# A change to a kernel

A Trainium2 kernel in Tile for eight cores. Each change is traced through the code before it is run; then its result is given, and at the end why.

## The inputs

From the reference program:

~~~python
kernel_name = 'mk_xattn_ffn_d1_seqx_r4_9c4b88'
~~~

The reference program's inputs, by name, type and shape, before any split over the cores:

~~~text
x: bfloat16 [2, 1024, 256]
ctx_1024: bfloat16 [2, 77, 256]
L0_xattn_q_w: bfloat16 [256, 256]
L0_xattn_q_b: bfloat16 [256]
L0_xattn_kv_w: bfloat16 [512, 256]
L0_xattn_kv_b: bfloat16 [512]
L0_xattn_qn_w: bfloat16 [16]
L0_xattn_qn_b: bfloat16 [16]
L0_xattn_kn_w: bfloat16 [16]
L0_xattn_kn_b: bfloat16 [16]
L0_xattn_out_w: bfloat16 [256, 256]
L0_xattn_out_b: bfloat16 [256]
L0_ffn_gate_w: bfloat16 [256, 8]
L0_ffn_w1: bfloat16 [8, 256, 1024]
L0_ffn_b1: bfloat16 [8, 1024]
L0_ffn_w2: bfloat16 [8, 1024, 256]
L0_ffn_b2: bfloat16 [8, 256]
~~~

## The kernel

This version passes the check below.

~~~python
import numpy as np
import ml_dtypes
import concourse.bass as bass
import concourse.tile as tile
from concourse import mybir
from concourse.dve_ops import TENSOR_SCALAR_MUL_SAT as COPY
from concourse.libnrt import get_dma_mask_from_physical
from concourse.replica_groups import PhysicalAddress, logical_to_physical_core_id
BF = mybir.dt.bfloat16
F16 = mybir.dt.float16
F32 = mybir.dt.float32
U32 = mybir.dt.uint32
I32 = mybir.dt.int32
AF = mybir.ActivationFunctionType
ALU = mybir.AluOpType
AX = mybir.AxisListType
ENG = mybir.EngineType
H, HD, S2, D, F, E = 16, 16, 77, 256, 1024, 8
NF = F // 128
NS = 512
CAP = 256
WHY = "top-2 picks of 256 tokens: a count is in 1..256 after the clamp, an offset in 0..512"
def input_shard_spec():
    return {
        "x": ("core_a", ("core_b", "hbm"), None),
        "ctx_1024": ("core_a", None, None),
    }
def _consts():
    ident = np.eye(128, dtype=np.float32)
    g = np.arange(128) // HD
    cmat = ident - (g[:, None] == g[None, :]) / HD
    i = np.arange(128)
    utri = (i[:, None] < i[None, :]).astype(np.float32)
    mask = g[:, None] == np.arange(8)[None, :]
    early = np.concatenate([ident, cmat], 1).astype(ml_dtypes.bfloat16)
    late = np.concatenate([utri, mask], 1).astype(ml_dtypes.bfloat16)
    return early, late
def _rope():
    inv = 1.0 / 10000.0 ** (np.arange(0, HD, 2, dtype=np.float64) / HD)
    tab = np.zeros((8, 128, 2, 2, HD), np.float32)
    for r in range(8):
        pos = (r % 4) * 256 + 2 * np.arange(128)[:, None] + np.arange(2)[None]
        ang = (pos[..., None].astype(np.float32) * inv.astype(np.float32)).astype(np.float64)
        tab[r, :, 0, :, 0::2] = tab[r, :, 0, :, 1::2] = np.cos(ang) * 0.25
        tab[r, :, 1, :, 0::2] = -np.sin(ang) * 0.25
        tab[r, :, 1, :, 1::2] = np.sin(ang) * 0.25
    return tab.reshape(8 * 128, 4 * HD)
def kernel(tc, ins, outs):
    nc = tc.nc
    ins = {k: v[tuple(slice(None) for _ in v.shape)] for k, v in ins.items()}
    out = outs[0][:, :, :]
    early_np, late_np = _consts()
    early_d = nc.inline_tensor(early_np, name="c_early")
    late_d = nc.inline_tensor(late_np, name="c_late")
    rope_d = nc.inline_tensor(_rope(), name="c_rope")
    pre = "L0_xattn_"
    with (
        tc.tile_pool(name="w", bufs=1) as W,
        tc.tile_pool(name="wk", bufs=2) as K,
        tc.tile_pool(name="ps", bufs=5, space=bass.MemoryType.PSUM) as P,
    ):
        x = W.tile([128, 2, D], BF, name="x")
        ctx = W.tile([S2, D], BF, name="ctx")
        kvw = W.tile([128, 4, D], BF, name="kvw")
        qw = W.tile([128, 2, D], BF, name="qw")
        ow = W.tile([128, 2, D], BF, name="ow")
        ce = W.tile([128, 256], BF, name="ce")
        cl = W.tile([128, 128 + 8], BF, name="cl")
        iota = W.tile([128, NS], F16, name="iota")
        rope = W.tile([128, 2, 2, HD], F32, name="rope")
        nrow = W.tile([1, 4, HD], BF, name="nrow")
        qb = W.tile([128, 2], BF, name="qb")
        kvb = W.tile([128, 2], BF, name="kvb")
        obc = W.tile([128, 2], BF, name="obc")
        vb = W.tile([1, D], BF, name="vb")
        ob = W.tile([1, D], BF, name="ob")
        gw = W.tile([128, 2, E], BF, name="gw")
        b1r = W.tile([128, 128], BF, name="b1r")
        b2 = W.tile([E, D], BF, name="b2")
        w1 = [W.tile([128, 2, F], BF, name=f"w1_{e}") for e in range(E)]
        w2 = [W.tile([128, NF, D], BF, name=f"w2_{e}") for e in range(E)]
        col = lambda ap: ap.rearrange("(o p) -> p o", p=128)
        nc.gpsimd.memset(b1r[:], 0.0)
        with tc.manual_schedule(engines={ENG.SP, ENG.Pool, ENG.Activation}):
            nc.scalar.preload_act_table_set("natural_log_exp_and_others")
            nc.sync.dma_start(out=x[:], in_=ins["x"][0].rearrange("(p t) d -> p t d", t=2))
            nc.scalar.dma_start(out=ce[:], in_=early_d[:, :])
            nc.sync.dma_start(out=qw[:], in_=ins[pre + "q_w"].rearrange("(o p) d -> p o d", p=128))
            nc.scalar.dma_start(out=ctx[:], in_=ins["ctx_1024"][0])
            nc.sync.dma_start(out=qb[:], in_=col(ins[pre + "q_b"]), allow_slow_non_contiguous=True)
            nc.scalar.dma_start(out=kvb[:], in_=col(ins[pre + "kv_b"][0:D]), allow_slow_non_contiguous=True)
            nc.sync.dma_start(out=kvw[:], in_=ins[pre + "kv_w"].rearrange("(o p) d -> p o d", p=128))
            for i, n in enumerate(("qn_w", "qn_b", "kn_w", "kn_b")):
                nc.gpsimd.dma_start(out=nrow[:, (i + 2) % 4, :], in_=ins[pre + n].unsqueeze(0))
            pid = nc.sync.partition_id()
            nc.sync.dma_start(out=rope[:], in_=rope_d[bass.ds(pid * 128, 128), :].rearrange("p (a t d) -> p a t d", a=2, t=2))
            nc.sync.dma_start(out=cl[:], in_=late_d[:, :])
            nc.sync.dma_start(out=ow[:], in_=ins[pre + "out_w"].rearrange("(o p) d -> p o d", p=128))
            nc.sync.dma_start(out=gw[:], in_=ins["L0_ffn_gate_w"].rearrange("(o p) e -> p o e", p=128))
            nc.gpsimd.dma_start(out=vb[:], in_=ins[pre + "kv_b"][D:].unsqueeze(0))
            nc.gpsimd.dma_start(out=ob[:], in_=ins[pre + "out_b"].unsqueeze(0))
            nc.gpsimd.dma_start(out=obc[:], in_=col(ins[pre + "out_b"]), allow_slow_non_contiguous=True)
            nc.sync.dma_start(out=w1[0][:], in_=ins["L0_ffn_w1"][0].rearrange("(o p) f -> p o f", p=128))
            nc.sync.dma_start(out=w2[0][:], in_=ins["L0_ffn_w2"][0].rearrange("(o p) d -> p o d", p=128))
            nc.sync.dma_start(out=b1r[0 : E * NF, :], in_=ins["L0_ffn_b1"].rearrange("e (k p) -> (e k) p", p=128))
            nc.sync.dma_start(out=b2[:], in_=ins["L0_ffn_b2"][:, :])
            for e in range(1, E):
                nc.sync.dma_start(out=w1[e][:], in_=ins["L0_ffn_w1"][e].rearrange("(o p) f -> p o f", p=128))
                nc.sync.dma_start(out=w2[e][:], in_=ins["L0_ffn_w2"][e].rearrange("(o p) d -> p o d", p=128))
        ident, cmat = ce[:, 0:128], ce[:, 128:256]
        utri = cl[:, 0:128]
        kmask = W.tile([128, 8, S2], BF, name="kmask")
        R2 = range(2)
        def bank(shape, dt=F32, tag="p", bufs=None, name="pt"):
            return P.tile(shape, dt, tag=tag, name=name, **({"bufs": bufs} if bufs else {}))
        hv = lambda ap: ap.rearrange("p (h d) -> p h d", h=H)
        def rstd(dst, src, epscol, scale=1.0):
            nc.scalar.activation(out=dst, in_=src, func=AF.Ln, bias=epscol, scale=scale)
            nc.scalar.activation(out=dst, in_=dst, func=AF.Exp, scale=-0.5)
        def hilo(dst, src):
            nc.gpsimd.tensor_copy(out=dst[..., 0, :], in_=src)
            nc.gpsimd.tensor_tensor(out=dst[..., 1, :], in0=src, in1=dst[..., 0, :], op=ALU.subtract)
        ones = W.tile([128, 128], BF, name="ones")
        c256 = W.tile([128, 128], BF, name="c256")
        eps = W.tile([128, 2], F32, name="eps")
        kpad = W.tile([S2, H, 32], BF, name="kpad")
        vaug = W.tile([S2, H, 17], BF, name="vaug")
        qpad = [W.tile([128, H, 32], BF, name=f"qpad{t}") for t in R2]
        sel = W.tile([128, 2, E, CAP], BF, name="sel")
        yT = [W.tile([128, NS + CAP], BF, name=f"yT{h}") for h in range(2)]
        landing = W.tile([128, 8, 2, D], BF, name="landing")
        iota8 = W.tile([128, E], U32, name="iota8")
        clamp = W.tile([1, 2, E], F32, name="clamp")
        xn = W.tile([128, 2, D], BF, name="xn")
        mv1 = W.tile([128, 2, 2], F32, name="mv1")
        rs1 = W.tile([128, 2], F32, name="rs1")
        qwT = W.tile([128, 2, D], BF, name="qwT")
        owT = W.tile([128, 2, D], BF, name="owT")
        kwT = W.tile([128, 2, D], BF, name="kwT")
        vwT = W.tile([128, 2, D], BF, name="vwT")
        ctxT = W.tile([128, 2, S2], BF, name="ctxT")
        xnT = [W.tile([128, 2, 128], BF, name=f"xnT{t}") for t in R2]
        xT = [W.tile([128, 2, 128], BF, name=f"xT{t}") for t in R2]
        nw = W.tile([128, 4, HD], BF, name="nw")
        qbr = W.tile([1, D], BF, name="qbr")
        kbr = W.tile([1, D], BF, name="kbr")
        def wT(src, dst, rhs, eng):
            ps = bank([128, 2, 2, 128])
            for ch in R2:
                for o in R2:
                    nc.tensor.matmul(ps[:, ch, o, :], lhsT=src[:, o, ch * 128 : ch * 128 + 128], rhs=rhs, start=True, stop=True)
            eng(out=dst[:], in_=ps[:].rearrange("p c o n -> p c (o n)"))
        def tr2(src, dst, eng):
            ps = bank([128, 2, 128], BF)
            for ch in R2:
                nc.tensor.transpose(ps[:, ch, :], src(ch), ident)
            eng(out=dst[:], in_=ps[:])
        junk = W.tile([128, 512], BF, name="junk")
        vcopy, acopy = nc.vector.tensor_copy, nc.scalar.copy
        nc.gpsimd.memset(sel[:, 0, :, 128:], 0.0)
        nc.gpsimd.iota(iota[:], pattern=[[1, NS]], base=1, channel_multiplier=0, allow_small_or_imprecise_dtypes=True)
        nc.gpsimd.iota(iota8[:], pattern=[[1, E]], base=0, channel_multiplier=0)
        with tc.manual_schedule(engines={ENG.PE, ENG.DVE, ENG.Activation, ENG.Pool}):
            nc.vector.memset(ones[:], 1.0)
            nc.vector.memset(junk[:], 0.0)
            nc.vector.memset(eps[:, 0:1], 1e-5)
            nc.vector.memset(eps[:, 1:2], 1e-6)
            nc.vector.memset(c256[:], 1.0 / D)
            nc.vector.memset(clamp[:, 0, :], 1.0)
            nc.vector.memset(clamp[:, 1, :], 0.0)
            nc.vector.memset(kpad[:], 0.0)
            nc.vector.memset(kpad[:, :, 16:17], -1.0)
            nc.vector.memset(vaug[:], 1.0)
            nc.vector.memset(qpad[0][:], 0.0)
            nc.vector.memset(qpad[1][:], 0.0)
            acc = [bank([128, 512], tag="acc", bufs=2, name=f"acc{t}") for t in R2]
            accd = [acc[t][:, 0:D] for t in R2]
            spare = bank([128, 512], tag="ga", bufs=1, name="spare")
            def warm(n, cols=256):
                for _ in range(n):
                    nc.tensor.matmul(spare[:, 0:cols], lhsT=ones[:], rhs=junk[:, 0:cols], start=True, stop=True)
            warm(7, 512)
            for t in R2:
                st = K.tile([128, 6], F32, name="st")
                nc.vector.bn_stats(out=st[:], in_=x[:, t, :])
                nc.vector.bn_aggr(out=mv1[:, t, :], in_=st[:])
                rstd(rs1[:, t : t + 1], mv1[:, t, 1:2], eps[:, 0:1])
            for t in R2:
                nc.vector.tensor_scalar(out=xn[:, t, :], in0=x[:, t, :], scalar1=mv1[:, t, 0:1], scalar2=rs1[:, t : t + 1], op0=ALU.subtract, op1=ALU.mult)
            wT(qw, qwT, cmat, acopy)
            ps = bank([128, 2, S2 + 1], BF)
            for ch in R2:
                nc.tensor.transpose(ps[:, ch, 0:S2], ctx[:, ch * 128 : ch * 128 + 128], ident[0:S2, 0:S2])
            acopy(out=ctxT[:], in_=ps[:, :, 0:S2])
            def centred_row(b, dst):
                ps = bank([1, D])
                for o in R2:
                    nc.tensor.matmul(ps[:, o * 128 : o * 128 + 128], lhsT=b[:, o : o + 1], rhs=cmat, start=True, stop=True)
                acopy(out=dst[:], in_=ps[:])
            centred_row(qb, qbr)
            tr2(lambda ch: xn[:, 0, ch * 128 : ch * 128 + 128], xnT[0], vcopy)
            tr2(lambda ch: xn[:, 1, ch * 128 : ch * 128 + 128], xnT[1], vcopy)
            qps = []
            for t in R2:
                q = bank([128, D])
                qps.append(q)
                for ch in R2:
                    nc.tensor.matmul(q[:], lhsT=xnT[t][:, ch, :], rhs=qwT[:, ch, :], start=ch == 0, stop=False)
                nc.tensor.matmul(q[:], lhsT=ones[0:1, :], rhs=qbr[:], start=False, stop=True)
            sq = [W.tile([128, D], F32, name=f"q{t}sq") for t in R2]
            ksq = W.tile([S2, D], F32, name="ksq")
            qm = W.tile([128, 2, H], F32, name="qm")
            qr = W.tile([128, 2, H], F32, name="qr")
            km = W.tile([S2, H], F32, name="km")
            kr = W.tile([S2, H], F32, name="kr")
            qsb = [W.tile([128, H, HD], BF, name=f"qsb{t}") for t in R2]
            qsw = [W.tile([128, H, HD], BF, name=f"qsw{t}") for t in R2]
            def square(dst, src):
                nc.scalar.activation(out=dst[:], in_=src, func=AF.Square)
            def headsum(dst, src):
                nc.vector.reduce_sum(out=dst, in_=src[:].rearrange("p (h d) -> p h d", h=H), axis=AX.X)
            def swapped(t, s):
                q4 = qps[t][:].rearrange("p (h i two) -> p h i two", h=H, two=2)
                s4 = qsw[t][:].rearrange("p h (i two) -> p h i two", two=2)
                acopy(out=s4[:, :, :, s], in_=q4[:, :, :, 1 - s])
            square(sq[0], qps[0][:])
            square(sq[1], qps[1][:])
            headsum(qm[:, 0, :], sq[0])
            wT(kvw[:, 0:2], kwT, cmat, vcopy)
            centred_row(kvb, kbr)
            nps = bank([128, 4, HD])
            nc.tensor.matmul(nps[:], lhsT=ones[0:1, :], rhs=nrow[:], start=True, stop=True)
            vcopy(out=nw[:], in_=nps[:])
            headsum(qm[:, 1, :], sq[1])
            acopy(out=qsb[0][:], in_=hv(qps[0][:]))
            swapped(0, 0)
            swapped(0, 1)
            warm(2, 512)
            kps = bank([S2, D])
            for ch in R2:
                nc.tensor.matmul(kps[:], lhsT=ctxT[:, ch, :], rhs=kwT[:, ch, :], start=ch == 0, stop=False)
            nc.tensor.matmul(kps[:], lhsT=ones[0:1, 0:S2], rhs=kbr[:], start=False, stop=True)
            square(ksq, kps[:])
            acopy(out=qsb[1][:], in_=hv(qps[1][:]))
            nc.scalar.activation(out=qr[:], in_=qm[:], func=AF.Ln, bias=eps[:, 1:2], scale=1.0 / HD)
            swapped(1, 0)
            for t in R2:
                nc.tensor.matmul(accd[t], lhsT=ident, rhs=x[:, t, :], start=True, stop=False, skip_group_check=True)
            ghl = W.tile([128, 2, 2, E], BF, name="ghl")
            Ghl = W.tile([128, 2, 2, E], BF, name="Ghl")
            obg = W.tile([1, 2, E], BF, name="obg")
            gwc = W.tile([128, 2, E], F32, name="gwc")
            Gf = W.tile([128, 2, E], F32, name="Gf")
            obf = W.tile([1, E], F32, name="obf")
            gmb = W.tile([128, E], F32, name="gmb")
            warm(5, 512)
            gmean = bank([128, E])
            for ch in R2:
                nc.tensor.matmul(gmean[:], lhsT=c256[:], rhs=gw[:, ch, :], start=ch == 0, stop=ch == 1)
            tabA = W.tile([128, 2, HD], BF, name="tabA")
            tabB = W.tile([128, 2, HD], BF, name="tabB")
            tabR = W.tile([128, 2, HD], BF, name="tabR")
            tmpR = W.tile([128, 2, HD], F32, name="tmpR")
            tmpS = W.tile([128, 2, HD], F32, name="tmpS")
            nsw = W.tile([128, 2, HD], BF, name="nsw")
            bc = lambda ap: ap.unsqueeze(1).to_broadcast([128, 2, HD])
            cos, sin = rope[:, 0], rope[:, 1]
            nc.gpsimd.tensor_copy(out=kmask[:], in_=cl[:, 128:136].unsqueeze(2).to_broadcast([128, 8, S2]))
            nc.gpsimd.tensor_tensor(out=tabA[:], in0=cos, in1=bc(nw[:, 2, :]), op=ALU.mult)
            for s in R2:
                nc.gpsimd.tensor_copy(out=nsw[:, :, s::2], in_=nw[:, 2:4, 1 - s :: 2])
            nc.gpsimd.tensor_tensor(out=tabB[:], in0=sin, in1=bc(nsw[:, 0, :]), op=ALU.mult)
            nc.gpsimd.tensor_tensor(out=tmpR[:], in0=cos, in1=bc(nw[:, 3, :]), op=ALU.mult)
            nc.gpsimd.tensor_tensor(out=tmpS[:], in0=sin, in1=bc(nsw[:, 1, :]), op=ALU.mult)
            nc.gpsimd.tensor_tensor(out=tabR[:], in0=tmpR[:], in1=tmpS[:], op=ALU.add)
            kt = W.tile([S2, H, HD], BF, name="kt")
            kc = W.tile([S2, H, HD], BF, name="kc")
            hk = lambda ap: ap.unsqueeze(1).to_broadcast([S2, H, HD])
            hb = lambda ap: ap.unsqueeze(1).to_broadcast([128, H, HD])
            qc = [W.tile([128, H, HD], BF, name=f"qc{t}") for t in R2]
            t1 = [W.tile([128, H, HD], BF, name=f"t1{t}") for t in R2]
            t2 = [W.tile([128, H, HD], BF, name=f"t2{t}") for t in R2]
            def q_mults(t, eng):
                eng.tensor_tensor(out=t1[t][:], in0=qsb[t][:], in1=hb(tabA[:, t, :]), op=ALU.mult)
                if t == 0:
                    headsum(km[:], ksq)
                eng.tensor_tensor(out=t2[t][:], in0=qsw[t][:], in1=hb(tabB[:, t, :]), op=ALU.mult)
            def q_scaled(t):
                nc.vector.tensor_add(out=t1[t][:], in0=t1[t][:], in1=t2[t][:])
                nc.vector.tensor_tensor(out=t1[t][:], in0=t1[t][:], in1=qr[:, t, :].unsqueeze(2).to_broadcast([128, H, HD]), op=ALU.mult)
            def q_out(t):
                nc.vector.tensor_tensor(out=qc[t][:], in0=t1[t][:], in1=hb(tabR[:, t, :]), op=ALU.add)
            q_mults(0, nc.vector)
            nc.scalar.activation(out=kr[:], in_=km[:], func=AF.Ln, bias=eps[0:S2, 1:2], scale=1.0 / HD)
            nc.scalar.activation(out=qr[:], in_=qr[:], func=AF.Exp, scale=-0.5)
            nc.scalar.activation(out=kr[:], in_=kr[:], func=AF.Exp, scale=-0.5)
            swapped(1, 1)
            q_mults(1, nc.gpsimd)
            acopy(out=gmb[:], in_=gmean[:])
            tr2(lambda ch: x[:, 0, ch * 128 : ch * 128 + 128], xT[0], acopy)
            tr2(lambda ch: x[:, 1, ch * 128 : ch * 128 + 128], xT[1], acopy)
            warm(2, 512)
            q_scaled(0)
            nc.vector.tensor_tensor(out=kt[:], in0=hv(kps[:]), in1=kr[:].unsqueeze(2).to_broadcast([S2, H, HD]), op=ALU.mult)
            q_out(0)
            nc.vector.tensor_tensor(out=kt[:], in0=kt[:], in1=hk(nw[0:S2, 0, :]), op=ALU.mult)
            nc.vector.tensor_add(out=t1[1][:], in0=t1[1][:], in1=t2[1][:])
            nc.vector.tensor_tensor(out=kc[:], in0=kt[:], in1=hk(nw[0:S2, 1, :]), op=ALU.add)
            nc.vector.tensor_tensor(out=t1[1][:], in0=t1[1][:], in1=qr[:, 1, :].unsqueeze(2).to_broadcast([128, H, HD]), op=ALU.mult)
            nc.gpsimd.tensor_copy(out=kpad[:, :, 0:HD], in_=kc[:])
            kT = W.tile([128, 2, S2], BF, name="kT")
            kbd = [W.tile([128, 8, S2], BF, name=f"kbd{hh}") for hh in R2]
            kTp = W.tile([128, 4, S2], BF, name="kTp")
            ps = bank([128, 2, S2 + 1], BF)
            for hh in R2:
                nc.tensor.transpose(ps[:, hh, 0:S2], kc[:, 8 * hh : 8 * hh + 8, :], ident[0:S2, 0:S2])
            acopy(out=kT[:], in_=ps[:, :, 0:S2])
            nc.gpsimd.tensor_tensor(out=kbd[1][:], in0=kmask[:], in1=kT[:, 1, :].unsqueeze(1).to_broadcast([128, 8, S2]), op=ALU.mult)
            nc.vector.tensor_tensor(out=kbd[0][:], in0=kmask[:], in1=kT[:, 0, :].unsqueeze(1).to_broadcast([128, 8, S2]), op=ALU.mult)
            qT = [W.tile([128, 2, 128], BF, name=f"qT{t}") for t in R2]
            tr2(lambda ch: qc[0][:, 8 * ch : 8 * ch + 8, :], qT[0], acopy)
            q_out(1)
            for t in R2:
                nc.gpsimd.tensor_copy(out=qpad[t][:, :, 0:HD], in_=qc[t][:])
            nc.gpsimd.tensor_tensor(out=gwc[:], in0=gw[:], in1=gmb[:].unsqueeze(1).to_broadcast([128, 2, E]), op=ALU.subtract)
            hilo(ghl, gwc[:])
            ps = bank([128, 4, S2 + 1], BF)
            for hg in range(4):
                nc.tensor.transpose(ps[:, hg, 0:S2], kpad[:, 4 * hg : 4 * hg + 4, :], ident[0:S2, 0:S2])
            acopy(out=kTp[:], in_=ps[:, :, 0:S2])
            warm(2)
            def maxima(t, hqs):
                for hq in hqs:
                    hh, h0 = hq // 2, (hq % 2) * 4
                    s1 = bank([128, 4, S2])
                    nc.tensor.matmul(s1[:], lhsT=qT[t][:, hh, :], rhs=kbd[hh][:, h0 : h0 + 4, :], start=True, stop=True)
                    nc.vector.reduce_max(out=qpad[t][:, 4 * hq : 4 * hq + 4, HD : HD + 1], in_=s1[:], axis=AX.X)
            qTp = [W.tile([128, 4, 128], BF, name=f"qTp{t}") for t in R2]
            pT = [W.tile([S2, 4, 4, 128], BF, name=f"pT{t}") for t in R2]
            def qpadT(t, eng):
                ps = bank([128, 4, 128], BF)
                for hg in range(4):
                    nc.tensor.transpose(ps[:, hg, :], qpad[t][:, 4 * hg : 4 * hg + 4, :], ident)
                eng(out=qTp[t][:], in_=ps[:])
            def scores(t, gs):
                sT = [bank([S2, 4, 128], name="sT") for _ in gs]
                for hg in range(4):
                    for g, b in zip(gs, sT):
                        nc.tensor.matmul(b[:, hg, :], lhsT=kTp[32 * g : 32 * g + 32, hg, :], rhs=qTp[t][32 * g : 32 * g + 32, hg, :], start=True, stop=True)
                for g, b in zip(gs, sT):
                    nc.scalar.activation(out=pT[t][:, g], in_=b[:], func=AF.Exp)
            oT = [W.tile([128, 2, 128], BF, name=f"oT{t}") for t in R2]
            on = [W.tile([128, H, HD], BF, name=f"on{t}") for t in R2]
            def values(t, o, g):
                for hg in range(4):
                    h = 4 * hg + g
                    nc.tensor.matmul(o[:, h, :], lhsT=pT[t][:, g, hg, :], rhs=vaug[:, h, :], start=True, stop=True)
            def normalise(t, o):
                ors = K.tile([128, H], F32, name="ors")
                nc.vector.reciprocal(out=ors[:], in_=o[:, :, 16])
                nc.vector.tensor_tensor(out=on[t][:], in0=o[:, :, 0:HD], in1=ors[:].unsqueeze(2).to_broadcast([128, H, HD]), op=ALU.mult)
            wT(kvw[:, 2:4], vwT, ident, acopy)
            maxima(0, range(2))
            tr2(lambda ch: qc[1][:, 8 * ch : 8 * ch + 8, :], qT[1], acopy)
            warm(1)
            vps = bank([S2, D])
            for ch in R2:
                nc.tensor.matmul(vps[:], lhsT=ctxT[:, ch, :], rhs=vwT[:, ch, :], start=ch == 0, stop=False)
            nc.tensor.matmul(vps[:], lhsT=ones[0:1, 0:S2], rhs=vb[:], start=False, stop=True)
            acopy(out=vaug[:, :, 0:HD], in_=hv(vps[:]))
            maxima(0, range(2, 4))
            wT(ow, owT, ident, acopy)
            maxima(1, range(1))
            warm(1)
            qpadT(0, acopy)
            maxima(1, range(1, 3))
            gps = bank([128, 3, E])
            for c in R2:
                for i in range(4):
                    nc.tensor.matmul(gps[:, c, :], lhsT=ow[:, i // 2, c * 128 : c * 128 + 128], rhs=ghl[:, i // 2, i % 2, :], start=i == 0, stop=i == 3)
            for i in range(4):
                nc.tensor.matmul(gps[0:1, 2, :], lhsT=obc[:, i // 2 : i // 2 + 1], rhs=ghl[:, i // 2, i % 2, :], start=i == 0, stop=i == 3)
            b1p = bank([128, 128], BF)
            nc.tensor.transpose(b1p[:], b1r[:], ident)
            b1c = W.tile([128, E * NF], F32, name="b1c")
            acopy(out=Gf[:], in_=gps[:, 0:2, :])
            acopy(out=obf[:], in_=gps[0:1, 2, :])
            acopy(out=b1c[:], in_=b1p[:, 0 : E * NF])
            hilo(Ghl, Gf[:])
            hilo(obg, obf[:])
            warm(2)
            maxima(1, range(3, 4))
            scores(0, (0, 1))
            warm(2)
            qpadT(1, vcopy)
            warm(1)
            scores(0, (2, 3))
            warm(2)
            scores(1, (0, 1))
            warm(2)
            o0 = bank([128, H, 17])
            for g in range(4):
                values(0, o0, g)
            normalise(0, o0)
            warm(2)
            scores(1, (2, 3))
            warm(2)
            lg = bank([128, 2, E], name="lg")
            for t in R2:
                for i in range(4):
                    nc.tensor.matmul(lg[:, t, :], lhsT=xT[t][:, i // 2, :], rhs=ghl[:, i // 2, i % 2, :], start=t == 0 and i == 0, stop=False, skip_group_check=True)
            tr2(lambda ch: on[0][:, 8 * ch : 8 * ch + 8, :], oT[0], vcopy)
            for t in R2:
                for i in R2:
                    nc.tensor.matmul(lg[:, t, :], lhsT=ones[0:1, :], rhs=obg[:, i, :], start=False, stop=False, skip_group_check=True)
                nc.tensor.matmul(accd[t], lhsT=ones[0:1, :], rhs=ob[:], start=False, stop=False, skip_group_check=True)
            def project(t):
                for ch in R2:
                    nc.tensor.matmul(accd[t], lhsT=oT[t][:, ch, :], rhs=owT[:, ch, :], start=False, stop=ch == 1, skip_group_check=True)
                for i in range(4):
                    nc.tensor.matmul(lg[:, t, :], lhsT=oT[t][:, i // 2, :], rhs=Ghl[:, i // 2, i % 2, :], start=False, stop=i == 3, skip_group_check=True)
            project(0)
            cm = W.tile([128, 2, 2, 2, E], BF, name="cm")
            mm = W.tile([128, 2, E], BF, name="mm")
            top = W.tile([128, 2, 8], F32, name="top")
            tix = W.tile([128, 2, 8], U32, name="tix")
            dl = W.tile([128, 2], F32, name="dl")
            mv2 = W.tile([128, 2, 2], F32, name="mv2")
            rs2 = W.tile([128, 2], F32, name="rs2")
            xn2 = W.tile([128, 2, D], BF, name="xn2")
            g12 = W.tile([128, 2, 2], F32, name="g12")
            ge = W.tile([128, 2], F32, name="ge")
            nm = W.tile([128, 2], F32, name="nm")
            cst = {eng: [getattr(nc, eng).to_reg(v) for v in vs] for eng, vs in (("tensor", (1,)), ("scalar", (1, CAP, 2)), ("vector", (1, CAP, 2)))}
            slot = W.tile([128, 2, E], F32, name="slot")
            ints = W.tile([1, 2, E], I32, name="ints")
            i8 = iota8[:].unsqueeze(1).to_broadcast([128, 2, E])
            cnt = bank([1, 2, E])
            pos = bank([128, 3, E])
            def pick(e):
                for t in R2:
                    w = CAP if t else 128
                    nc.vector.tensor_scalar(out=sel[:, t, e, 0:w], in0=iota[:, 0:w], scalar1=slot[:, t, e : e + 1], scalar2=None, op0=ALU.is_equal)
            def choose(t, mid=lambda: None):
                nc.vector.max(out=top[:, t, :], in_=lg[:, t, :])
                mid()
                nc.vector.max_index(out=tix[:, t, :], in_max=top[:, t, :], in_values=lg[:, t, :])
                tb = tix[:, t, 0:2].unsqueeze(2).to_broadcast([128, 2, E])
                nc.vector.tensor_tensor(out=cm[:, t, :, 0, :], in0=i8, in1=tb, op=ALU.is_equal)
                nc.vector.tensor_tensor(out=cm[:, t, :, 1, :], in0=i8, in1=tb, op=ALU.is_gt)
                nc.vector.tensor_add(out=mm[:, t], in0=cm[:, t, 0, 0, :], in1=cm[:, t, 1, 0, :])
            def count(t):
                for i in R2:
                    nc.tensor.matmul(pos[:, t, :], lhsT=utri, rhs=cm[:, t, i, 0, :], start=t + i == 0, stop=False, skip_group_check=True)
                if t:
                    for i in R2:
                        nc.tensor.matmul(pos[:, 1, :], lhsT=ones[:], rhs=cm[:, 0, i, 0, :], start=False, stop=i == 1, skip_group_check=True)
                for i in R2:
                    nc.tensor.matmul(cnt[:], lhsT=ones[:, 0:1], rhs=cm[:, t, i], start=t + i == 0, stop=t + i == 2)
            def slots(t):
                nc.vector.scalar_tensor_tensor(out=slot[:, t, :], in0=pos[:, t, :], scalar=1.0, in1=mm[:, t, :], op0=ALU.add, op1=ALU.mult)
            st2 = [W.tile([128, 6], F32, name=f"st2{t}") for t in R2]
            def stats(t):
                nc.vector.bn_aggr(out=mv2[:, t, :], in_=st2[t][:])
                rstd(rs2[:, t : t + 1], mv2[:, t, 1:2], eps[:, 0:1])
            def apply(t):
                nc.vector.scalar_tensor_tensor(out=nm[:, t : t + 1], in0=mv2[:, t, 0:1], scalar=-1.0, in1=rs2[:, t : t + 1], op0=ALU.mult, op1=ALU.mult)
                nc.scalar.activation(out=xn2[:, t, :], in_=accd[t], func=AF.Identity, scale=rs2[:, t : t + 1], bias=nm[:, t : t + 1])
            o1 = bank([128, H, 17])
            for g in range(4):
                values(1, o1, g)
            nc.vector.bn_stats(out=st2[0][:], in_=accd[0])
            normalise(1, o1)
            warm(5)
            tr2(lambda ch: on[1][:, 8 * ch : 8 * ch + 8, :], oT[1], acopy)
            warm(2)
            choose(0, lambda: stats(0))
            apply(0)
            project(1)
            warm(1)
            count(0)
            warm(4)
            nc.vector.bn_stats(out=st2[1][:], in_=accd[1])
            choose(1, lambda: stats(1))
            slots(0)
            count(1)
            for u in range(4):
                nc.tensor.matmul(pos[:, 2, :], lhsT=ones[:], rhs=cm[:, u // 2, u % 2, 1, :], start=False, stop=u == 3, skip_group_check=True)
            ups = [bank([128, 2, CAP], name=f"up{b}") for b in range(4)]
            def clear(b):
                nc.tensor.matmul(ups[b][:], lhsT=ones[:], rhs=junk[:], start=True, stop=False, skip_group_check=True)
            warm(1)
            clear(0)
            clear(1)
            apply(1)
            nc.scalar.preload_act_table_set("gelu_and_others")
            nc.vector.tensor_tensor(out=ints[:], in0=cnt[:], in1=clamp[:], op=ALU.max)
            slots(1)
            pick(0)
            psum = W.tile([128, 3, E], F32, name="psum")
            nc.vector.tensor_scalar(out=psum[:], in0=pos[:], scalar1=0.5, scalar2=None, op0=ALU.add)
            def load(eng, ap, hi):
                _, vals = nc.values_load_multi_w_load_instructions(ap, engines=[eng], min_val=0, max_val=hi, skip_runtime_bounds_check_because=WHY)
                return vals
            iv = ints[:].rearrange("p a e -> p (a e)")
            pe_n = load(ENG.PE, iv[:, 0:E], CAP)
            dve_n = load(ENG.DVE, iv[:, 0:E], CAP)
            act_n = load(ENG.Activation, iv[:, 0:E], CAP)
            pick(1)
            hT = [W.tile([128, NF, CAP], BF, name=f"hT{i}") for i in R2]
            xg = [W.tile([128, 2, CAP], BF, name=f"xg{i}") for i in range(3)]
            s_ev = [tc.alloc_semaphore(f"s_ev{h}") for h in R2]
            sg = W.tile([128, 2, NS], BF, name="sg")
            sgT = W.tile([128, 4, 2, 128], BF, name="sgT")
            def shapes(e):
                r1, r2 = nc.tensor.shape_register(2 * e), nc.tensor.shape_register(2 * e + 1)
                c1, = cst["tensor"]
                one = (c1, c1)
                nc.tensor.move_shape([r1, r2], [[(c1, pe_n[e]), one, one, one], [(0, pe_n[e]), one, one, one]])
                ra, rb = nc.scalar.shape_register(2 * e), nc.scalar.shape_register(2 * e + 1)
                c1, cap, c2 = cst["scalar"]
                one = (c1, c1)
                nc.scalar.move_shape([ra, rb], [[(c1, act_n[e]), (cap, c2), one, one], [(0, act_n[e]), (c1, c2), one, one]])
                rv, rh = nc.vector.shape_register(2 * e), nc.vector.shape_register(2 * e + 1)
                c1, cap, c2 = cst["vector"]
                one = (c1, c1)
                nc.vector.move_shape([rv, rh], [[(c1, dve_n[e]), (cap, c2), one, one], [(c1, dve_n[e]), one, one, one]])
                return r1, r2, ra, rv, rh, rb
            def gather(e):
                r1, ra, rv = rg[e][0], rg[e][2], rg[e][3]
                ps = bank([128, 2, CAP], name="ga", **({} if e == 1 else dict(tag="ga", bufs=1)))
                for ch in R2:
                    for t in R2:
                        nc.tensor.matmul(ps[:, ch, :].shape_from_register(r1), lhsT=xn2[:, t, ch * 128 : ch * 128 + 128], rhs=sel[:, t, e, :].shape_from_register(r1), start=t == 0, stop=t == 1)
                if e < 2:
                    vcopy(out=xg[e % 3][:].shape_from_register(rv), in_=ps[:].shape_from_register(rv))
                else:
                    nc.scalar.activation(out=xg[e % 3][:].shape_from_register(ra), in_=ps[:].shape_from_register(ra), func=AF.Copy)
            AHEAD = (0, 1)
            def bias_ahead(e, b):
                nc.scalar.activation(out=ups[b][:].shape_from_register(rg[e][2]), in_=b1c[:, e * NF + 2 * b : e * NF + 2 * b + 2].unsqueeze(2).to_broadcast([128, 2, CAP]).shape_from_register(rg[e][5]), func=AF.Copy)
            def up(e):
                r1, r2, ra = rg[e][:3]
                for b in range(4):
                    ps = ups[b]
                    for j in R2:
                        f = 2 * b + j
                        for ch in R2:
                            nc.tensor.matmul(ps[:, j, :].shape_from_register(r1), lhsT=w1[e][:, ch, f * 128 : f * 128 + 128], rhs=xg[e % 3][:, ch, :].shape_from_register(r1), start=j + ch == 0 and b not in AHEAD, stop=False, skip_group_check=True)
                        if e == 0 or b not in AHEAD:
                            nc.tensor.matmul(ps[:, j, :].shape_from_register(r1), lhsT=b1r[:], rhs=ident[:, e * NF + f : e * NF + f + 1].to_broadcast([128, CAP]).shape_from_register(r2), start=False, stop=False, skip_group_check=True)
                    nc.scalar.activation(out=hT[e % 2][:, 2 * b : 2 * b + 2, :].shape_from_register(ra), in_=ps[:].shape_from_register(ra), func=AF.Gelu)
                    if b - 1 in AHEAD and e + 1 < E:
                        bias_ahead(e + 1, b - 1)
            def down(e):
                r1, rh = rg[e][0], rg[e][4]
                halves = e == E - 1
                ps = [bank([128, 2, CAP], name="dn")]
                ps.append(bank([128, 2, CAP], name="dn", tag="ga", bufs=1) if halves else ps[0])
                for h in R2:
                    for f in range(NF):
                        nc.tensor.matmul(ps[h][:, h, :].shape_from_register(r1), lhsT=w2[e][:, f, h * 128 : h * 128 + 128], rhs=hT[e % 2][:, f, :].shape_from_register(r1), start=f == 0, stop=f == NF - 1)
                    if halves or h:
                        for g in (h,) if halves else R2:
                            with tc.tile_critical(name=f"ev{e}{g}", done={(s_ev[g], 1): [yT[g], ps[g]]}):
                                nc.vector.custom_op(COPY, out=yT[g][:, bass.ds(dve_o[e], CAP)].shape_from_register(rh), in0=ps[g][:, g, :].shape_from_register(rh), s0=1.0, s1=1.0, imm2=3.38e38).then_inc(s_ev[g], 1)
            gateb = W.tile([128, 2, E], BF, name="gateb")
            gm = W.tile([128, 2, 2, E], F32, name="gm")
            pall = W.tile([128, 2, E], F32, name="pall")
            pm = W.tile([128, 2, 2, E], F32, name="pm")
            place = W.tile([128, 2, 2], F32, name="place")
            gateT = W.tile([E, 2, 128], BF, name="gateT")
            def scatter_places():
                nc.gpsimd.tensor_tensor(out=gm[:], in0=cm[:, :, :, 0, :], in1=g12[:].unsqueeze(3).to_broadcast([128, 2, 2, E]), op=ALU.mult)
                nc.gpsimd.tensor_tensor(out=gateb[:], in0=gm[:, :, 0], in1=gm[:, :, 1], op=ALU.add)
                nc.gpsimd.tensor_tensor(out=pall[:], in0=psum[:, 0:2, :], in1=psum[:, 2, :].unsqueeze(1).to_broadcast([128, 2, E]), op=ALU.add)
                nc.gpsimd.tensor_tensor(out=pm[:], in0=cm[:, :, :, 0, :], in1=pall[:].unsqueeze(2).to_broadcast([128, 2, 2, E]), op=ALU.mult)
            oh = [[W.tile([128, NS], BF, name=f"oh{t}{i}") for i in R2] for t in R2]
            def scatter_rows(t):
                for i in R2:
                    nc.vector.tensor_scalar(out=oh[t][i][:], in0=iota[:], scalar1=place[:, t, i : i + 1], scalar2=g12[:, t, i : i + 1], op0=ALU.is_equal, op1=ALU.mult)
                nc.vector.tensor_add(out=sg[:, t, :], in0=oh[t][0][:], in1=oh[t][1][:])
            def scatter_matrix(t):
                ps = bank([128, 4, 128], BF, tag="ga", bufs=1)
                for k in range(4):
                    nc.tensor.transpose(ps[:, k, :], sg[:, t, k * 128 : k * 128 + 128], ident)
                vcopy(out=sgT[:, :, t, :], in_=ps[:])
            def gate_transposed():
                nc.vector.reduce_sum(out=place[:], in_=pm[:], axis=AX.X)
                ps = bank([E, 2, 128], BF, tag="ga", bufs=1)
                for t in R2:
                    nc.tensor.transpose(ps[:, t, :], gateb[:, t, :], ident)
                vcopy(out=gateT[:], in_=ps[:])
            def gate_bias():
                for t in R2:
                    nc.tensor.matmul(accd[t], lhsT=gateT[:, t, :], rhs=b2[:], start=False, stop=False, skip_group_check=True)
            def gate_values():
                nc.vector.tensor_tensor(out=dl[:], in0=top[:, :, 1], in1=top[:, :, 0], op=ALU.subtract)
                nc.vector.tensor_tensor(out=ge[:], in0=dl[:], in1=rs2[:], op=ALU.mult)
                nc.scalar.activation(out=ge[:], in_=ge[:], func=AF.Tanh, scale=0.5)
                for i in R2:
                    nc.gpsimd.tensor_scalar(out=g12[:, :, i], in0=ge[:], scalar1=0.5 if i else -0.5, scalar2=0.5, op0=ALU.mult, op1=ALU.add)
            rg = {}
            rg[0] = shapes(0)
            gather(0)
            rg[1] = shapes(1)
            gather(1)
            dve_o = load(ENG.DVE, iv[:, E:], NS)
            pick(2)
            extra = {
                1: [scatter_places], 2: [gate_transposed], 3: [lambda: scatter_rows(0)], 4: [gate_bias, lambda: scatter_rows(1)],
                5: [lambda: scatter_matrix(0)], 6: [lambda: scatter_matrix(1)],
            }
            for e in range(E + 1):
                if e < E:
                    up(e)
                if e + 2 < E:
                    rg[e + 2] = shapes(e + 2)
                    if e == 0:
                        gather(2)
                if e:
                    for f in extra.get(e, ()):
                        f()
                    down(e - 1)
                if 2 < e + 2 < E:
                    gather(e + 2)
                if e + 3 < E:
                    pick(e + 3)
                if e == 0:
                    gate_values()
            ys = W.tile([128, 4, D], BF, name="ys")
            res = W.tile([128, 2, D], BF, name="res")
            tps = [bank([128, 2, 128], BF, name=f"tp{k}") for k in range(4)]
            for h in R2:
                for k in range(4):
                    nc.tensor.transpose(tps[k][:, h, :], yT[h][:, k * 128 : k * 128 + 128], ident)
            for k in range(4):
                (acopy if k % 2 else vcopy)(out=ys[:, k, :], in_=tps[k][:].rearrange("p h d -> p (h d)"))
            for t in R2:
                for k in range(4):
                    nc.tensor.matmul(accd[t], lhsT=sgT[:, k, t, :], rhs=ys[:, k, :], start=False, stop=k == 3, skip_group_check=True)
            for t in R2:
                (vcopy if t else acopy)(out=res[:, t, :], in_=accd[t])
        of = out.rearrange("b s d -> (b s) d")
        parts = [(t, slice(64 * q, 64 * q + 64)) for t in range(2) for q in range(2)]
        with tc.collective(replica_groups=[list(range(8))], shared_outs=[landing[:]], sems=4) as cc:
            recv = cc.sems
            for arm in tc.SwitchCoreId([mybir.EngineType.Pool, mybir.EngineType.SP, mybir.EngineType.Activation], n=256):
                rank = arm.logical % 8
                base = arm.logical - rank
                to = logical_to_physical_core_id(base, arm.node_id_4)
                if rank:
                    pa = PhysicalAddress.from_phys(to, node_id=arm.node_id_4)
                    mask = get_dma_mask_from_physical(int(arm) % 128, to)
                    for (t, p), sem in zip(parts, recv):
                        cc.remote_dma(landing[p, rank, t, :], res[p, t, :], remote_sem=sem, pid=pa.pnc, routing_id=pa.rid, dma_engine_mask=mask)
                else:
                    cc.wait_entry_barrier(synchronizes=[landing[:]])
                    tot = 0
                    for r in range(1, 8):
                        src = logical_to_physical_core_id(base + r, arm.node_id_4)
                        tot += bin(get_dma_mask_from_physical(src, to)).count("1")
                    ot = of.rearrange("(r p t) d -> t p r d", r=8, t=2)
                    for t, eng in zip(range(2), (nc.sync, nc.scalar)):
                        eng.dma_start(out=ot[t][:, 0], in_=res[:, t, :])
                    for i, ((t, p), sem) in enumerate(zip(parts, recv)):
                        cc.wait_inc(sem, tot, acquire=[landing[p, :, t, :]])
                        (nc.scalar if i % 2 else nc.sync).dma_start(out=ot[t][p, 1:8], in_=landing[p, 1:8, t, :])
~~~

## The check

Each version is built for the chip and then run in the instruction-level simulator with its race detector on. The run must end, and the outputs must be finite and agree with the reference within bounds. A version can fail by a data race, a semaphore race, a deadlock, NaN or inf, wrong values, a read of memory that it has not written, or a refusal by the build. The simulator fills memory that was never written with NaN and refuses most reads of bytes that still belong to an earlier tile. Tile gives a tile its slot at its first write; tiles of one tag take their slots in the order in which the code first writes them, while other ready work may be reordered; a deadlock over slots is found when the kernel is built. The race detector takes semaphore waits and drains, with what follows from them, as order. Queue order serves between TensorE's matmuls and transposes, except in the row-tile case below; on another engine it does not order a compute instruction's write after an earlier compute instruction's read, whatever the distance. It also counts as data races, when nothing orders them, two engines on one PSUM bank and 32-partition quadrant, reads included; two matmuls from different row tiles of one tiling mode into one bank and quadrant; and two Pool instructions in which different Q7 cores both read or both write the same 16 partitions, the cores being counted from each operand's start partition. A wait on an engine's compute instruction covers its earlier compute instructions. Most reads of SBUF or PSUM bytes last written under another tensor's name are refused, padding included.

## Change 1, to the kernel above

~~~diff
--- before.py
+++ after.py
@@ -492,6 +492,7 @@
             warm(1)
             clear(0)
             clear(1)
+            clear(2)
             apply(1)
             nc.scalar.preload_act_table_set("gelu_and_others")
             nc.vector.tensor_tensor(out=ints[:], in0=cnt[:], in1=clamp[:], op=ALU.max)
@@ -536,8 +537,11 @@
                     vcopy(out=xg[e % 3][:].shape_from_register(rv), in_=ps[:].shape_from_register(rv))
                 else:
                     nc.scalar.activation(out=xg[e % 3][:].shape_from_register(ra), in_=ps[:].shape_from_register(ra), func=AF.Copy)
-            AHEAD = (0, 1)
+            AHEAD = (0, 1, 2)
             def bias_ahead(e, b):
+                if b == 0:
+                    nc.gpsimd.tensor_copy(out=ups[b][:], in_=b1c[:, e * NF : e * NF + 2].unsqueeze(2).to_broadcast([128, 2, CAP]))
+                    return
                 nc.scalar.activation(out=ups[b][:].shape_from_register(rg[e][2]), in_=b1c[:, e * NF + 2 * b : e * NF + 2 * b + 2].unsqueeze(2).to_broadcast([128, 2, CAP]).shape_from_register(rg[e][5]), func=AF.Copy)
             def up(e):
                 r1, r2, ra = rg[e][:3]
@@ -550,7 +554,7 @@
                         if e == 0 or b not in AHEAD:
                             nc.tensor.matmul(ps[:, j, :].shape_from_register(r1), lhsT=b1r[:], rhs=ident[:, e * NF + f : e * NF + f + 1].to_broadcast([128, CAP]).shape_from_register(r2), start=False, stop=False, skip_group_check=True)
                     nc.scalar.activation(out=hT[e % 2][:, 2 * b : 2 * b + 2, :].shape_from_register(ra), in_=ps[:].shape_from_register(ra), func=AF.Gelu)
-                    if b - 1 in AHEAD and e + 1 < E:
+                    if b and e + 1 < E:
                         bias_ahead(e + 1, b - 1)
             def down(e):
                 r1, rh = rg[e][0], rg[e][4]
~~~

### Trace

1. The diff, hunk by hunk.
   - Hunk 1 adds `clear(2)`: a TensorE matmul of `ones` by `junk` (zeros) into all of `ups[2]`, one PSUM bank, `start=True`.
   - Hunk 2 sets `AHEAD = (0, 1, 2)`. It also gives `bias_ahead` a branch for `b == 0`: `nc.gpsimd.tensor_copy(out=ups[b][:], in_=b1c[...])`, full shape [128, 2, CAP] F32, with no shape register.
   - Hunk 3 changes the guard `b - 1 in AHEAD and e + 1 < E` to `b and e + 1 < E`.

2. Hunk 1: is `ups[2]` allocated and writable at that place? `ups = [bank([128, 2, CAP], name=f"up{b}") for b in range(4)]` stands before `clear`. The tag is "p" with 5 slots, and a slot is given at first write.
   - Before: first writes ran up0, up1 (the clears), then gather(1)'s "ga" under tag "p" (e == 1 takes no override), then up2 and up3 in up(0).
   - After: up0, up1, up2, then gather(1)'s bank, then up3.
   - Tiles alive in tag "p" near the clears: `cnt` (read by `ints`), `pos` (read by `slots(1)` and `psum`), and `lg`, last read by `choose(1)`.
   - Slots at clear(2): cnt, pos, up0 and up1 fill four of the five, and up2 takes the fifth once `lg`, `o1` and the transpose bank are released. `lg` is last read by max_index in choose(1), which precedes `count(1)` on its data. No release depends on a later TensorE instruction.
   - gather(1) then needs a slot from `cnt` or `pos`. Those are released by `ints`, `slots(1)` and `psum`, all earlier in DVE order than gather(1)'s copy and waiting on no later matmul. up3 needs the next one. At that time the tag holds up0, up1, up2, gather(1) and up3, five in all, cnt and pos being released. down(0)'s "dn" takes gather(1)'s slot after its vcopy. No cycle appears.

3. Hunk 2, `AHEAD`. In `up(0)`, `start=j + ch == 0 and b not in AHEAD` is now False for b = 2. The bank was cleared and zeroed over all 512 columns and all four quadrants by clear(2), so bits are set and the data is zero. For e == 0 the b1r bias matmul is still issued, since `e == 0 or b not in AHEAD` holds. Values for b = 2, e = 0 close correctly.

4. Hunk 3 by hand. b = 0: guard false. b = 1: bias_ahead(e+1, 0). b = 2: bias_ahead(e+1, 1). b = 3: bias_ahead(e+1, 2). Before, the guard gave `b - 1` in {0, 1}, thus b = 1 and 2; now 2 is added. At e = 7, `e + 1 < E` is false. Bank 3 is never seeded and keeps start=True on its first matmul. For bank 2 the Activation seed comes after its own Gelu read, and later matmuls add onto it where bits are set. `rg[e+1]` exists: rg[1] before up(0), and rg[e+2] is filled after up(e). This closes on the guard and `rg[e + 2] = shapes(e + 2)`.

5. The new branch in `bias_ahead`: which memory is `ups[0]`? `bank` calls `P.tile`, and `P` is the pool opened with `space=bass.MemoryType.PSUM`. So the out operand of the Pool instruction is PSUM. Input `b1c` is `W.tile([128, E * NF], F32)` in SBUF, fine on its own. Does any route let GpSimd write there? The Trainium skill's PSUM page states that GpSimd can neither read nor write PSUM, and that an operation of that engine with a PSUM operand fails the back end's verifier with "GPSIMD Instructions cannot access PSUM". The call names `nc.gpsimd` explicitly, so no engine choice by Tile reroutes it.

6. Is the branch reached? `up(0)` runs b = 1 with e + 1 = 1 < 8, so `bias_ahead(1, 0)` takes `if b == 0` and emits the copy. It recurs for e = 0 to 6, seven instructions. They are in straight-line unrolled Python, so every build contains them. The suspicion is followed to its failure: an illegal operand for the engine.

7. Apart from legality: the full-width write covers columns past the expert's count, but up(e) and Gelu use only `r1` and `ra` columns, so the extra columns would be harmless. Input shape [128, 2] broadcast to [128, 2, 256] matches the output's 512. The data dependency on Gelu of bank 0 would be tracked by Tile. None of this matters for an instruction that cannot be built.

8. Weighing. Hunk 1 and the bank-2 seeding hold up in slots and values. The Pool copy into `ups[0]` is certain on every schedule and is met while building, before any simulated run, so neither a race nor values would be reached first. The forecast is a refusal by the build over GpSimd with a PSUM destination.

Verdict before the run: the build refuses it (chance of passing: 2 in 100).

### Result

The version was refused by the build.

~~~text
ValueError: I-860 (InstTensorCopy): outs[0], tensor 'up0_722', is in PSUM, which the Pool engine (nc.gpsimd) cannot read or write, and the compiler refuses it. Issue this instruction on nc.vector or nc.scalar, or give it a tensor in SBUF
~~~

## Trying a fix

Step 5 found this fault: the message's `outs[0]`, tensor `up0_722`, is `ups[0]`, the PSUM output of the `nc.gpsimd.tensor_copy` in `bias_ahead`. The repair must supply an engine with PSUM access; `nc.vector` keeps the seed off Activation, and no other Pool call names PSUM.

~~~diff
--- before.py
+++ after.py
@@ -541,5 +541,5 @@
             def bias_ahead(e, b):
                 if b == 0:
-                    nc.gpsimd.tensor_copy(out=ups[b][:], in_=b1c[:, e * NF : e * NF + 2].unsqueeze(2).to_broadcast([128, 2, CAP]))
+                    nc.vector.tensor_copy(out=ups[b][:], in_=b1c[:, e * NF : e * NF + 2].unsqueeze(2).to_broadcast([128, 2, CAP]))
                     return
                 nc.scalar.activation(out=ups[b][:].shape_from_register(rg[e][2]), in_=b1c[:, e * NF + 2 * b : e * NF + 2 * b + 2].unsqueeze(2).to_broadcast([128, 2, CAP]).shape_from_register(rg[e][5]), func=AF.Copy)
~~~

VectorE may write F32 to PSUM, and the seed waits for the Gelu read of `ups[0]`, which needs no later VectorE work, so no cycle forms. Each next matmul on the bank waits for the seed and adds, since `clear(0)` set all bits. The extra columns go unread. The new risk is `clear(2)`, run for the first time: it needs the slot of `lg`, whose last reader `choose(1)` precedes it. Passing is very likely. Chance of passing: 92 in 100.

The patched version passed the check.

The run confirms that `nc.vector` may write `ups[0]`, and that `clear(2)` and the bank 2 seed hold in the check together with this edit; no run tested either hunk alone, and the patched version was not run on a chip. The patch cures the fault. It gives up the intended use of Pool: the full-width seed now stands in VectorE's queue. `nc.scalar`, as before the change, would also serve, but would put the seed back on Activation.

## Why change 1 failed

The deciding rule stands in both the message and the Trainium skill's PSUM page: GpSimd can neither read nor write PSUM. Before the change, `bias_ahead` issued every seed on `nc.scalar`, an engine that may write 4-byte elements to PSUM, and the on-chip operands of the Pool calls were all `W` tiles, in SBUF. VectorE may write F32 there as well, so the patched line names an engine that has the access.

On a chip. The build refuses this version, so no program exists and nothing reaches a chip.

The trace in hindsight. The forecast was right, by the right cause. Step 5 decided it, and step 6 added that the branch is reached, in seven instances, for `e` 0 to 6, which recounts correctly. Step 4's guard trips also recount.

Step 2 is true but incomplete in one place: "`pos` (read by `slots(1)` and `psum`)" leaves out `slots(0)`, which also reads `pos[:, 0, :]`, earlier in Vector order. Its slot conclusion is not touched by that.

The refusal itself does not settle the doubts about slots and the bank 2 seed. The patched version keeps `clear(2)` and `AHEAD = (0, 1, 2)` and passed, which supports both in the check. It also keeps the full-width seed of bank 0, so step 7's reading of the extra columns as harmless agrees with the run. No second fault showed.

To carry over. When a change puts any operation on `nc.gpsimd`, trace each on-chip operand back to its pool: if that pool is in PSUM, Pool can neither read nor write it. Then confirm that a loop trip reaches the call.
